# A change to a kernel

A Trainium2 kernel in raw Bass. Each change is traced through the code before it is run; then its result is given, and at the end why.

## The inputs

From the reference program:

~~~python
kernel_name = 'mk_conv_seq_d2_conv_nhwc256_87b617'
~~~

The reference program's inputs, by name, type and shape:

~~~text
x: float32 [4, 64, 64, 256]
L0_conv_norm_g: float32 [256]
L0_conv_norm_b: float32 [256]
L0_conv_in_proj_W: float32 [256, 768]
L0_conv_fwd_xproj_W: float32 [384, 64]
L0_conv_fwd_dt_W: float32 [48, 384]
L0_conv_fwd_dt_b: float32 [384]
L0_conv_fwd_A_log: float32 [384, 8]
L0_conv_fwd_D: float32 [384]
L0_conv_bwd_xproj_W: float32 [384, 64]
L0_conv_bwd_dt_W: float32 [48, 384]
L0_conv_bwd_dt_b: float32 [384]
L0_conv_bwd_A_log: float32 [384, 8]
L0_conv_bwd_D: float32 [384]
L0_conv_dw_kernel: float32 [3, 3, 1, 384]
L0_conv_pw_W: float32 [384, 384]
L0_conv_gate: float32 [384]
L0_conv_out_W: float32 [384, 256]
L0_conv_norm2_g: float32 [256]
L0_conv_norm2_b: float32 [256]
L0_conv_fuse_W1: float32 [256, 512]
L0_conv_fuse_b1: float32 [512]
L0_conv_fuse_W2: float32 [512, 256]
L0_conv_fuse_b2: float32 [256]
L1_conv_Wf: float32 [256, 32]
L1_conv_bf: float32 [32]
L1_conv_Wg: float32 [256, 32]
L1_conv_bg: float32 [32]
L1_conv_Wh: float32 [256, 256]
L1_conv_bh: float32 [256]
L1_conv_Wo: float32 [256, 256]
L1_conv_bo: float32 [256]
L1_conv_gamma: float32 [1]
~~~

## The kernel

This version passes the check below. Parts that the changes do not touch are left out, as marked.

~~~python
from contextlib import ExitStack
import concourse.bass as bass
from concourse import mybir
ALU = mybir.AluOpType
ACT = mybir.ActivationFunctionType
AX = mybir.AxisListType
F32 = mybir.dt.float32
F32R = mybir.dt.float32r
P = 128
B, H, W, C = 4, 64, 64, 256
INNER = 384
STATES = 8
RANK = 48
CK = C // 8
EPS = 1e-5
KB = C // P
CB = INNER // P
TOK = 512
TILES = B * H * W // TOK
PER_IMAGE = H * W // TOK
ROWS = TOK // W
T = 4
SPLIT = 3 * CK
# ... lines 24 to 49 left out
BACK_JOBS = psum_jobs(BACK)
LAG = 1
FRONT_BANKS, BACK_BANKS, DECAY_BANKS = 3, 2, 3
# ... lines 53 to 56 left out
PAIR_LIST = [op for tick in PAIR_OPS for op in tick]
PAIRS = STATES // 2
# ... lines 59 to 62 left out
def exact(k):
    return isinstance(k, int)
# ... lines 65 to 73 left out
    it = iteration_of(tile, step)
# ... lines 75 to 78 left out
    it = iteration_of(tile, step)
    at = jobs_of(it).index(step)
# ... lines 81 to 85 left out
    last = max(j for j in range(len(jobs)) if j % FRONT_BANKS == at)
# ... lines 87 to 94 left out
    at = PAIR_LIST.index(op) + 1
# ... lines 96 to 102 left out
def layer0(nc, keep, x, w, f_d, g_d, v_d, xres_d):
    ctx = ExitStack()
    with ctx:
        def sb(name, shape, dt=F32):
            return ctx.enter_context(nc.sbuf_tensor(name, shape, dt))
        def sem(name):
            return ctx.enter_context(nc.semaphore(name))
        gamma_sb = keep["gamma"]
        ident, ones = keep["ident"], keep["ones"]
# ... lines 112 to 123 left out
        at = iter(range(n_cols))
# ... lines 125 to 139 left out
        res_bc = keep["res_bc"]
# ... lines 141 to 175 left out
        psF = [ctx.enter_context(nc.psum_tensor(f"psF{i}", [P, 512], F32)) for i in range(FRONT_BANKS)]
        psB = [ctx.enter_context(nc.psum_tensor(f"psB{i}", [P, 512], F32)) for i in range(BACK_BANKS)]
        psD = [ctx.enter_context(nc.psum_tensor(f"psD{i}", [P, 512], F32)) for i in range(DECAY_BANKS)]
# ... lines 179 to 210 left out
        apart = sem("apart")
# ... lines 212 to 221 left out
        def iterations(eng, body, after=2):
# ... lines 223 to 247 left out
            def body(k, par, part):
                g = k - 1
                if part in ("all", "front", "noback") and not (exact(k) and k + 2 > TILES - 1):
                    sp.wait_ge(front_full, front_job(k + 1, "xnth"))
                    load_front(k + 2)
                if part in ("all", "tail", "back"):
                    sp.wait_ge(back_dve, emptied(g, "w21")[1])
                    sp.dma_start(xres_d[g], xb[:, :, :]).then_inc(res_stored, 16)
                    sp.wait_ge(fg_ok, g + 1)
                    for dst, r0, parts in ((f_d, 0, (fg_hi, fg_hi, fg_lo)), (g_d, CK, (fg_hi, fg_lo, fg_hi))):
                        for i, src in enumerate(parts):
                            sp.dma_start(dst[g, i * CK:(i + 1) * CK, :],
                                         src[r0:r0 + CK, :].bitcast(F32)).then_inc(fg_stored, 16)
                    if not exact(g) or g < TILES - 1:
                        sp.wait_ge(res_stored, 16 * (g + 1))
                        sp.wait_ge(back_full, back_job(g, "x1t1"))
                        load_back(g + 1)
                    for i in range(2):
                        sp.wait_ge(back_dve, emptied(g, f"v{i}")[1])
                        sp.dma_start(v_d[g, :, 2 * i:2 * i + 2, :], v_st[:, i, :, :].bitcast(F32)).then_inc(v_stored, 16)
# ... lines 268 to 272 left out
        def _(pe):
            def turn(out, in_):
                return pe.transpose(out, in_, ident[:, :])
            def front(step, f, par):
# ... lines 277 to 341 left out
                elif step.startswith("ut"):
# ... lines 343 to 345 left out
                    for cb in range(CB):
                        mm = turn(bank[:, cb * P:(cb + 1) * P], ut[:, cb, t * P:(t + 1) * P])
                mm.then_inc(front_full, 1)
            def back(step, g, par):
# ... lines 350 to 352 left out
                at = BACK_JOBS.index(step)
# ... lines 354 to 361 left out
                if kind == "yt":
                    if i == 0:
                        pe.wait_ge(state_ok, TILE_OPS * (g + 1))
                    for t in range(T):
                        mm = turn(bank[:, t * P:(t + 1) * P], y_tok[:, par, t, i * P:(i + 1) * P])
                elif kind == "out":
                    if i == 0:
                        pe.wait_ge(back_dve, emptied(g, "yt2")[1])
                    for t in range(2):
                        for cb in range(CB):
                            t4 = 2 * i + t
                            mm = pe.matmul(bank[:, t * C:(t + 1) * C], y_ch[:, cb, t4 * P:(t4 + 1) * P],
                                           out_w[:, cb, :], start=cb == 0, stop=cb == CB - 1)
                elif kind == "h2t":
                    if i == 0:
                        pe.wait_ge(stats2_ok, 5 * g + 5)
                    for t in range(T):
                        mm = turn(bank[:, t * P:(t + 1) * P], h2[:, t, i * P:(i + 1) * P])
                elif kind == "w1":
                    if i == 0:
                        pe.wait_ge(back_act, emptied(g, "h2t1")[1])
                    for kb in range(KB):
                        mm = pe.matmul(bank[:, :], w1[:, kb, i * P:(i + 1) * P], xt[:, kb, :],
                                       start=kb == 0, stop=kb == KB - 1)
                elif kind == "w2":
                    if i == 0:
                        pe.wait_ge(back_act, emptied(g, "w13")[1])
                    for t in range(2):
                        for fb in range(2 * KB):
                            t4 = 2 * i + t
                            mm = pe.matmul(bank[:, t * C:(t + 1) * C], hid[:, fb, t4 * P:(t4 + 1) * P],
                                           w2[:, fb, :], start=fb == 0, stop=fb == 2 * KB - 1)
                elif kind == "x1t":
                    if i == 0:
                        pe.wait_ge(back_dve, emptied(g, "w21")[1])
                    for t in range(T):
                        mm = turn(bank[:, t * P:(t + 1) * P], xb[:, t, i * P:(i + 1) * P])
                elif kind == "fg":
                    if i == 0:
                        pe.wait_ge(back_act, emptied(g, "x1t1")[1])
                    for kb in range(KB):
                        mm = pe.matmul(bank[0:2 * CK, :], fg_w[:, kb, :], xt[:, kb, :],
                                       start=kb == 0, stop=kb == KB - 1)
                elif kind == "v":
                    for t in range(2):
                        for kb in range(KB):
                            t4 = 2 * i + t
                            mm = pe.matmul(bank[:, t * C:(t + 1) * C], xt[:, kb, t4 * P:(t4 + 1) * P],
                                           value_w[:, kb, :], start=kb == 0, stop=kb == KB - 1)
                mm.then_inc(back_full, 1)
            def turn_decays(k, par, pair8, j):
                d, pair, n = pair8 // PAIRS, pair8 % PAIRS, j % 2
# ... lines 414 to 425 left out
                for cb in range(CB):
                    mm = turn(psD[j % DECAY_BANKS][:, cb * P:(cb + 1) * P], dec[:, pair8 % 2, n, cb, slot, :])
                mm.then_inc(dec_full, 1)
            def body(k, par, part):
                for tick, todo in ticks(k, part):
                    if part not in ("front", "back"):
                        turn_decays(k, par, tick // 6, tick % 6)
                    for step, tile, where in todo:
                        if where == "back":
                            back(step, tile, 1 - par)
                        else:
                            front(step, tile, 1 - par if where == "next" else par)
            iterations(pe, body)
        @block.scalar
        def _(act):
            def front(step, f, par):
# ... lines 442 to 456 left out
                elif job.startswith("inx"):
# ... lines 458 to 462 left out
                    dst = xp[:, cb, 1 + dr:dr + ROWS:2, 1:W + 1].rearrange("p wr (wc dc) -> p dc wr wc", dc=2)
# ... lines 464 to 483 left out
                elif job.startswith("z"):
# ... lines 485 to 487 left out
                    for dr in range(2):
                        src = xp[:, cb, 1 + dr:dr + ROWS:2, 1:W + 1].rearrange("p wr (wc dc) -> p dc wr wc", dc=2)
                        dst = r_sb[:, cb, dr * 256:(dr + 1) * 256].rearrange(
# ... lines 491 to 536 left out
            def decays(k, pair8):
                q = 2 * PAIRS * k + pair8
                d, pair = pair8 // PAIRS % 2, pair8 % PAIRS
# ... lines 540 to 543 left out
                first = 1 - d
# ... lines 545 to 550 left out
            def body(k, par, part):
                for tick, todo in ticks(k, part):
                    if tick in DECAYS_AT and part != "back":
                        slot = DECAYS_AT.index(tick)
                        if slot == 2 * PAIRS - 1 if part == "front" else part != "tail" or slot < 2 * PAIRS - 1:
                            decays(k, slot + 1)
                    for step, tile, where in todo:
                        if where == "back":
                            back(step, tile, 1 - par)
                        else:
                            front(step, tile, 1 - par if where == "next" else par)
            iterations(act, body)
        @block.gpsimd
        def _(pool):
            def multiply(f, step):
# ... lines 566 to 573 left out
                for dr in range(2):
                    src = xp[:, cb, 1 + dr:dr + ROWS:2, 1:W + 1].rearrange("p wr (wc dc) -> p dc wr wc", dc=2)
                    half = slice(dr * 256, (dr + 1) * 256)
# ... lines 577 to 581 left out
            def body(k, par, part):
                for tick, todo in ticks(k, part):
                    for step, tile, where in todo:
                        if step.startswith("dt"):
                            multiply(tile, step)
                        elif step == "ln2_norm":
                            pool.wait_ge(stats2_ok, 5 * tile + 5)
                            for t in range(T):
                                last = nc.gpsimd.tensor_tensor(xb[:, t, :], xb[:, t, :], b2_bc[:, :], ALU.add)
                            last.then_inc(bias2_ok, 1)
            iterations(pool, body)
        @block.vector
        def _(dve):
# ... lines 595 to 617 left out
            def front(step, f, par):
# ... lines 619 to 628 left out
                elif step.startswith("xnt"):
                    bank = psF[front_bank(f, step)]
                    dve.wait_ge(front_out, front_job(f, step))
                    if step == "xnth":
                        src, at = bank[:, 0:KB * P].rearrange("p (kb h n) -> p kb h n", kb=KB, h=2), slice(TOK // 2, None)
# ... lines 634 to 652 left out
            def back(step, g, par):
# ... lines 654 to 663 left out
                if step == "fg0":
                    dve.wait_ge(fg_high, g + 1)
                    nc.vector.tensor_tensor(fg_lo[0:2 * CK, :], fg_raw[0:2 * CK, :], fg_hi[0:2 * CK, :].bitcast(F32),
                                            ALU.subtract).then_inc(fg_ok, 1)
                    return
                if step.startswith("v"):
                    dve.wait_ge(v_high, 2 * g + i + 1)
                    nc.vector.tensor_tensor(v_st[:, i, :, C:2 * C], bank[:, :].rearrange("p (t c) -> p t c", t=2),
                                            v_st[:, i, :, 0:C].bitcast(F32), ALU.subtract).then_inc(back_dve, 1)
                    return
                dve.wait_ge(back_full, back_job(g, step))
                if step.startswith("yt"):
                    if i == 0:
                        dve.wait_ge(r_ok, CB * g + CB)
                    nc.vector.scalar_tensor_tensor(y_ch[:, i, :], bank[:, :], mix[:, 0, i:i + 1], r_sb[:, i, :],
                                                   ALU.mult, ALU.add).then_inc(y_half, 1)
                    dve.wait_ge(y_half, CB * g + i + 1)
                    nc.vector.tensor_tensor(y_ch[:, i, :], y_ch[:, i, :], q_sb[:, i, :],
                                            ALU.mult).then_inc(back_dve, 1)
                else:
                    half = xb[:, 2 * i:2 * i + 2, :].rearrange("p t c -> p (t c)")
# ... lines 685 to 688 left out
                    nc.vector.tensor_tensor(half, bank[:, :], half, ALU.add).then_inc(back_dve, 1)
            def states(k, par, pair8, j):
                d, pair = pair8 // PAIRS, pair8 % PAIRS
                def scalar(step, n, what):
                    at = 2 * pair + n + (STATES if what == "c" else 0)
                    return bc[:, par, token_of(d, step), d, at:at + 1]
                def done(op):
                    dve.wait_ge(state_ok, state_op(k, d, pair, op))
                def y_before(op):
                    if op[2] == "b":
                        done(op[:2] + "a")
                    elif pair > 0:
                        dve.wait_ge(state_ok, state_op(k, d, pair - 1, op[:2] + "b"))
                    elif d == 1:
                        dve.wait_ge(state_ok, state_op(k, 0, PAIRS - 1, "y3b"))
                def direct_term(j2):
                    t = token_of(d, 3 * j2)
                    coef = direct[:, par, t // 3, d, :]
                    if d == 0:
                        nc.vector.tensor_scalar(y_tok[:, par, t, :], u[:, d, t, :], coef, None,
                                                ALU.mult).then_inc(state_ok, 1)
                    else:
                        nc.vector.scalar_tensor_tensor(y_tok[:, par, t, :], u[:, d, t, :], coef, y_tok[:, par, t, :],
                                                       ALU.mult, ALU.add).then_inc(state_ok, 1)
                for op in PAIR_OPS[j]:
                    step, n = int(op[1]), "ab".index(op[2])
                    p_t, s_t = p_st[:, n, :], s_st[:, n, :]
                    if op[0] == "p":
# ... lines 717 to 732 left out
                        if step == 1:
                            nc.vector.scalar_tensor_tensor(p_t, u[:, d, token_of(d, 0), :], scalar(0, n, "b"), dec_ps,
                                                           ALU.mult, ALU.mult).then_inc(state_ok, 1)
                        else:
                            nc.vector.tensor_tensor(p_t, s_t, dec_ps, ALU.mult).then_inc(state_ok, 1)
                    elif op[0] == "s":
                        done(f"p{step}{op[2]}" if step == 1 else f"y1{op[2]}")
                        nc.vector.scalar_tensor_tensor(s_t, u[:, d, token_of(d, step), :], scalar(step, n, "b"), p_t,
                                                       ALU.mult, ALU.add).then_inc(state_ok, 1)
                    else:
# ... lines 743 to 745 left out
                        if op[2] == "a" and pair == 0 and d == 0 and step < 3:
                            nc.vector.tensor_scalar(y_t, src, scalar(step, n, "c"), None, ALU.mult).then_inc(state_ok, 1)
                        else:
                            y_before(op)
                            nc.vector.scalar_tensor_tensor(y_t, src, scalar(step, n, "c"), y_t,
                                                           ALU.mult, ALU.add).then_inc(state_ok, 1)
# ... lines 752 to 757 left out
            def body(k, par, part):
                late = []
                for tick, todo in ticks(k, part):
                    if part not in ("front", "back"):
                        states(k, par, tick // 6, tick % 6)
                    late.append(todo)
                    due = [late.pop(0)] if len(late) > LAG else []
                    if tick == TICKS - 1:
                        due += late
                    for step, tile, where in sum(due, []):
                        if where == "back":
                            back(step, tile, 1 - par)
                        else:
                            front(step, tile, 1 - par if where == "next" else par)
            iterations(dve, body)
def prepare(nc, w, m):
    ctx = ExitStack()
    with ctx:
        def sem(name):
            return ctx.enter_context(nc.semaphore(name))
        wh, wo, wh_t = (m["hid"][:, i, :].rearrange("p (b c) -> p b c", b=KB) for i in range(3))
        bh_rep = m["hid"][:, 3, 0:KB * P].rearrange("p (b c) -> p b c", b=KB)
        bo_bc = m["hid"][:, 3, KB * P:KB * P + C]
# ... lines 781 to 787 left out
        ident, ones = m["ident"], m["ones"]
        ps, psB, psD = m["psF"], m["psB"], m["psD"]
# ... lines 790 to 799 left out
        loads = [
# ... lines 801 to 807 left out
            (m["gamma_sb"][:, :], w["gamma"].partition_broadcast(P)),
# ... lines 809 to 821 left out
        for cb in range(CB):
            vectors.append((m["taps"][:, cb, :], dw[cb]))
        n_loads = len(loads) + len(vectors)
        with nc.Block() as block:
            @block.sync
            def _(sp):
                for dst, src in loads:
                    sp.dma_start(dst, src).then_inc(loaded, 16)
                for dst, src in vectors:
                    sp.dma_start(dst, src, allow_slow_non_contiguous=True).then_inc(loaded, 16)
                sp.wait_ge(loaded, 16 * n_loads)
            @block.gpsimd
            def _(pool):
                nc.gpsimd.memset(ident[:, :], 0.0).then_inc(built, 1)
                nc.gpsimd.memset(ones[:, :], 1.0)
# ... lines 837 to 840 left out
                nc.gpsimd.affine_select(out=ident[:, :], in_=ident[:, :], compare_op=ALU.not_equal, fill=1.0,
                                        base=0, pattern=[[-1, P]], channel_multiplier=1).then_inc(built, 1)
                nc.gpsimd.memset(m["edge"][:, 0:2 * TILES:2 * PER_IMAGE], 0.0)
                nc.gpsimd.memset(m["edge"][:, 2 * PER_IMAGE - 1:2 * TILES:2 * PER_IMAGE], 0.0).then_inc(built, 1)
            @block.scalar
            def _(act):
# ... lines 847 to 850 left out
                nc.scalar.activation(a_log[:, :, :, :], a_log[:, :, :, :], ACT.Exp).then_inc(act_ok, 1)
            @block.tensor
            def _(pe):
                pe.wait_ge(built, 4)
                pe.wait_ge(loaded, 16 * n_loads)
                for jb in range(KB):
                    for cb in range(KB):
                        mm = pe.transpose(ps[0][:, (jb * KB + cb) * P:(jb * KB + cb + 1) * P],
                                          wh[:, cb, jb * P:(jb + 1) * P], ident[:, :])
                mm.then_inc(pe_ok, 1)
                pe.wait_ge(dve_ok, 1)
                for cb in range(KB):
                    for jb in range(KB):
                        mm = pe.matmul(ps[1][:, cb * C:(cb + 1) * C], wh_t[:, jb, cb * P:(cb + 1) * P], wo[:, jb, :],
                                       start=jb == 0, stop=jb == KB - 1)
                for jb in range(KB):
                    mm = pe.matmul(ps[2][:, 0:C], bh_rep[:, jb, :], wo[:, jb, :], start=jb == 0, stop=jb == KB - 1)
                mm.then_inc(pe_ok, 1)
                pe.wait_ge(split_done, 1)
                for blk in range(2 * CB):
                    for kb in range(KB):
                        mm = pe.matmul(psB[0][:, blk:blk + 1], in_raw[:, kb, blk * P:(blk + 1) * P],
                                       col[:, m["b1_c"][kb]:m["b1_c"][kb] + 1], start=kb == 0, stop=kb == KB - 1)
                for cb in range(CB):
                    for kb in range(KB):
                        at = (cb * KB + kb) * P
                        mm = pe.transpose(psD[at // TOK][:, at % TOK:at % TOK + P], in_g[:, kb, cb * P:(cb + 1) * P],
                                          ident[:, :])
                mm.then_inc(pe_ok, 1)
                pe.wait_ge(split_done, 2)
                for kb in range(KB):
                    for cb in range(CB):
                        mm = pe.matmul(psB[1][:, kb * P:(kb + 1) * P], in_gt[:, cb, kb * P:(kb + 1) * P],
                                       xproj_raw[:, cb, :], start=cb == 0, stop=cb == CB - 1)
                for cb in range(CB):
                    mm = pe.matmul(psD[2][:, 0:1], xproj_raw[:, cb, :], m["in_bias"][:, cb:cb + 1],
                                   start=cb == 0, stop=cb == CB - 1)
                mm.then_inc(pe_ok, 1)
            @block.vector
            def _(dve):
                dve.wait_ge(loaded, 16 * n_loads)
                dve.wait_ge(built, 4)
                for kb in range(KB):
                    c = m["g1_c"][kb]
                    last = nc.vector.tensor_scalar(in_g[:, kb, :], in_raw[:, kb, :], col[:, c:c + 1], None, ALU.mult)
# ... lines 896 to 899 left out
                nc.vector.tensor_tensor(m["in_w"][1][:, :, :], in_g, m["in_w"][0][:, :, :].bitcast(F32), ALU.subtract)
                dve.wait_ge(pe_ok, 1)
                nc.vector.tensor_copy(wh_t[:, :, :].rearrange("p b c -> p (b c)"), ps[0][:, :])
                for jb in range(KB):
                    c = m["bh_c"][jb]
                    last = nc.vector.tensor_scalar(bh_rep[:, jb, :], ones[:, :], col[:, c:c + 1], None, ALU.mult)
# ... lines 906 to 908 left out
                nc.vector.tensor_copy(in_gt[:, 0:2, :], psD[0][:, :].rearrange("p (cb n) -> p cb n", cb=2))
                nc.vector.tensor_copy(in_gt[:, 2, :], psD[1][:, 0:KB * P]).then_inc(split_done, 1)
                dve.wait_ge(pe_ok, 4)
                nc.vector.tensor_copy(m["proj_bias"][:, :], psD[2][:, 0:1])
                xproj_ps = psB[1][:, 0:KB * P].rearrange("p (kb n) -> p kb n", kb=KB)
                nc.vector.tensor_copy(m["xproj_w"][0][:, :, :], xproj_ps).then_inc(split_done_dve, 1)
                dve.wait_ge(split_done_dve, 2)
                nc.vector.tensor_tensor(m["xproj_w"][1][:, :, :], xproj_ps, m["xproj_w"][0][:, :, :].bitcast(F32),
                                        ALU.subtract)
                for cb in range(CB):
                    for tap in range(9):
                        nc.vector.tensor_scalar(m["conv_w"][:, cb, tap, :], ident[:, :],
                                                m["taps"][:, cb, tap:tap + 1], None, ALU.mult)
                dve.wait_ge(act_ok, 1)
                nc.vector.tensor_scalar(m["decay"][:, :, :, :], a_log[:, :, :, :], -1.0, None, ALU.mult)
                nc.vector.tensor_scalar(mix[:, 0, :], mix[:, 0, :], 0.5, None, ALU.mult)
                f0, b0 = m["df_c"][0], m["db_c"][0]
                nc.vector.tensor_tensor(mix[:, 3, :], col[:, f0:f0 + CB], col[:, b0:b0 + CB], ALU.add).then_inc(dve_ok, 1)
                dve.wait_ge(dve_ok, 2)
                nc.vector.tensor_tensor(mix[:, 2, :], mix[:, 3, :], mix[:, 0, :], ALU.mult)
                dve.wait_ge(pe_ok, 2)
                nc.vector.tensor_copy(m["value_w"][:, :, :].rearrange("p b c -> p (b c)"), ps[1][:, :])
                nc.vector.tensor_tensor(bo_bc, bo_bc, ps[2][:, 0:C], ALU.add).then_inc(dve_ok, 1)
                dve.wait_ge(dve_ok, 3)
                nc.vector.tensor_scalar(m["res_bc"][:, :], bo_bc, m["gamma_sb"][:, 0:1], None,
                                        ALU.mult).then_inc(dve_ok, 1)
# ... lines 935 to 945 stand in the diff
        def sb(name, shape, dt=F32):
            return ctx.enter_context(nc.sbuf_tensor(name, shape, dt))
        def ps(name):
            return ctx.enter_context(nc.psum_tensor(name, [P, 512], F32))
        def sem(name):
            return ctx.enter_context(nc.semaphore(name))
# ... lines 952 to 973 stand in the diff
        g_loaded = sem("g_loaded")
        res_loaded = [sem(f"res_loaded{i}") for i in range(2)]
        max_full = sem("max_full")
        max_out = sem("max_out")
# ... lines 978 to 1012 stand in the diff
            def load_keys_max(img):
                sp.dma_start(f_max[0:SPLIT, :, :].bitcast(F32),
                             f_d[bass.ds(img * PER_IMAGE, PER_IMAGE)].rearrange("j r n -> r j n")
# ... lines 1016 to 1022 stand in the diff
            def load_res(c, par):
                sp.dma_start(res[:, par, :, :], xres_d[c]).then_inc(res_loaded[par], 16)
            def store(c, par):
# ... lines 1026 to 1076 stand in the diff
                          start=True, stop=True).then_inc(max_full, 1)
            def spread_max(c):
                pe.wait_ge(max_ok, 4 * c + 2)
                for qt in range(QT):
                    mm = pe.matmul(ps_m[0][:, qt * P:(qt + 1) * P], ones[:, :], diag[:, qt, :], start=True, stop=True)
                mm.then_inc(bcast_ok, 1)
            def scores(c, par, img, m):
                if m == 0:
# ... lines 1085 to 1139 stand in the diff
                dve.wait_ge(max_full, KEYS * c + r + 1)
                qt, kc = r // PER_IMAGE, r % PER_IMAGE
                nc.vector.tensor_reduce(part_max[:, qt, kc:kc + 1], ps_m[r % 2][:, :], AX.X, ALU.max).then_inc(max_out, 1)
            def finish_max(c, what, par):
                if what == 0:
                    dve.wait_ge(max_out, KEYS * (c + 1) + 2)
                    nc.vector.tensor_reduce(row_max[:, :], part_max[:, :, :], AX.X, ALU.max).then_inc(max_ok, 1)
                elif what == 1:
                    dve.wait_ge(max_ok, 4 * c + 1)
                    for qt in range(QT):
                        last = nc.vector.tensor_scalar(diag[:, qt, :], ident[:, :], row_max[:, qt:qt + 1], -1.0,
                                                       ALU.mult, ALU.mult)
                    last.then_inc(max_ok, 1)
                elif what == 2:
                    dve.wait_ge(bcast_ok, c + 1)
                    nc.vector.tensor_copy(max_hi[96:P, :], ps_m[0][96:P, :]).then_inc(max_ok, 1)
                else:
# ... lines 1157 to 1200 stand in the diff
    f_d = nc.dram_tensor("keys_d", [TILES, SPLIT, TOK], F32, kind="Internal").ap()
    g_d = nc.dram_tensor("queries_d", [TILES, SPLIT, TOK], F32, kind="Internal").ap()
    v_d = nc.dram_tensor("values_d", [TILES, P, T, 2 * C], F32, kind="Internal").ap()
    xres_d = nc.dram_tensor("residual_d", [TILES, P, T, C], F32, kind="Internal").ap()
    with ExitStack() as ctx:
        keep = {
            "ident": ctx.enter_context(nc.sbuf_tensor("ident", [P, P], F32)),
            "ones": ctx.enter_context(nc.sbuf_tensor("ones", [P, P], F32)),
            "gamma": ctx.enter_context(nc.sbuf_tensor("gamma_sb", [P, 1], F32)),
            "res_bc": ctx.enter_context(nc.sbuf_tensor("res_bc", [P, C], F32)),
        }
        layer0(nc, keep, x, w, f_d, g_d, v_d, xres_d)
        layer1(nc, keep, f_d, g_d, v_d, xres_d, out)
_L0 = ['norm_g', 'norm_b', 'in_proj_W', 'fwd_xproj_W', 'fwd_dt_W', 'fwd_dt_b', 'fwd_A_log', 'fwd_D', 'bwd_xproj_W',
       'bwd_dt_W', 'bwd_dt_b', 'bwd_A_log', 'bwd_D', 'dw_kernel', 'pw_W', 'gate', 'out_W', 'norm2_g', 'norm2_b',
       'fuse_W1', 'fuse_b1', 'fuse_W2', 'fuse_b2']
_L1 = ['Wf', 'bf', 'Wg', 'bg', 'Wh', 'bh', 'Wo', 'bo', 'gamma']
def kernel(**inputs):
    import numpy as _np
    import concourse.bacc as _bacc
    from concourse import mybir as _mybir
    from concourse.bass_utils import run_bass_kernel_spmd as _run
    nc = _bacc.Bacc("TRN2", target_bir_lowering=False, num_devices=1)
    names = {"x": "x"} | {n: f"L0_conv_{n}" for n in _L0} | {n: f"L1_conv_{n}" for n in _L1}
    arrays, args = {}, {}
    for short, name in names.items():
# ... lines 1227 to 1229 left out
    out = nc.dram_tensor("out_0_dram", (B, H, W, C), F32, kind="ExternalOutput").ap()
# ... lines 1231 to 1233 left out
~~~

## The check

Each version is built for the chip and then run in the instruction-level simulator with its race detector on. The run must end, and the outputs must be finite and agree with the reference within bounds. A version can fail by a data race, a semaphore race, a deadlock, NaN or inf, wrong values, a read of memory that it has not written, or a refusal by the build. The simulator fills memory that was never written with NaN and refuses most reads of bytes that still belong to an earlier tile. The race detector takes semaphore waits and drains, with what follows from them, as order. Queue order serves between TensorE's matmuls and transposes, except in the row-tile case below; on another engine it does not order a compute instruction's write after an earlier compute instruction's read, whatever the distance. It also counts as data races, when nothing orders them, two engines on one PSUM bank and 32-partition quadrant, reads included; two matmuls from different row tiles of one tiling mode into one bank and quadrant; and two Pool instructions in which different Q7 cores both read or both write the same 16 partitions, the cores being counted from each operand's start partition. A wait on an engine's compute instruction covers its earlier compute instructions. Most reads of SBUF or PSUM bytes last written under another tensor's name are refused, padding included.

## Change 1, to the kernel above

~~~diff
--- before.py
+++ after.py
@@ -935,11 +935,15 @@
                 dve.wait_ge(dve_ok, 4)
 KEYS = PER_IMAGE * T
 QT = TOK // P
-MAX_STEPS = 28
+MAX_STEPS = 26
 MAX_AT = {}
 for _r in range(KEYS):
     MAX_AT.setdefault(_r * MAX_STEPS // KEYS, []).append(_r)
 MAX_REDUCE, MAX_DIAGONAL, MAX_SPREAD, MAX_ROWS = MAX_STEPS, MAX_STEPS + 1, MAX_STEPS + 2, MAX_STEPS + 3
+AHEAD = 2
+DEPTH = 4
+SUMS_AT, TURN_AT = 2, (4, 6)
+RES_AT = (4, 8, 12, 16)
 def layer1(nc, keep, f_d, g_d, v_d, xres_d, out):
     ctx = ExitStack()
     with ctx:
@@ -952,22 +956,26 @@
         ident, ones, gamma_sb = keep["ident"], keep["ones"], keep["gamma"]
         f_max = sb("f_max", [P, PER_IMAGE, TOK], F32R)
         f_st = sb("f_st", [P, PER_IMAGE, TOK], F32R)
-        vh = sb("vh", [P, KEYS, C + 2], F32R)
+        vh = sb("vh", [P, KEYS, C], F32R)
         vl = sb("vl", [P, KEYS, C], F32R)
         gq = [sb(f"gq{i}", [P, TOK], F32R) for i in range(2)]
-        probs = sb("probs", [P, 3, TOK])
-        ph = sb("ph", [P, 3, TOK], F32R)
-        pl = sb("pl", [P, 3, TOK], F32R)
+        probs = sb("probs", [P, DEPTH, TOK])
+        ph = sb("ph", [P, DEPTH, TOK], F32R)
+        pl = sb("pl", [P, DEPTH, TOK], F32R)
         part_max = sb("part_max", [P, QT, PER_IMAGE])
         row_max = sb("row_max", [P, QT])
         diag = sb("diag", [P, QT, P])
         max_hi = sb("max_hi", [P, TOK], F32R)
         pick = sb("pick", [P, 1])
         res = sb("res", [P, 2, QT, C])
-        total = sb("total", [P, QT, 1])
-        ps_o = [ps(f"ps_o{i}") for i in range(QT)]
+        sums = sb("sums", [P, TOK])
+        o_ch = sb("o_ch", [P, KB, TOK])
+        total = sb("total", [P, QT])
+        ps_o = [ps(f"ps_o{i}") for i in range(KB)]
         ps_s = [ps(f"ps_s{i}") for i in range(2)]
         ps_m = [ps(f"ps_m{i}") for i in range(2)]
+        ps_a = ps("ps_a")
+        ps_t = ps("ps_t")
         const_ok = sem("const_ok")
         fmax_loaded = sem("fmax_loaded")
         kv_loaded = [sem(f"kv_loaded{j}") for j in range(PER_IMAGE)]
@@ -978,35 +986,59 @@
         max_ok = sem("max_ok")
         bcast_ok = sem("bcast_ok")
         s_full = sem("s_full")
-        exp_ok = sem("exp_ok")
+        ph_ok = sem("ph_ok")
+        probs_ok = sem("probs_ok")
         pl_ok = sem("pl_ok")
-        pv_ok = sem("pv_ok")
+        acc_ok = sem("acc_ok")
+        hi_done = sem("hi_done")
+        lo_done = [sem(f"lo_done{i}") for i in range(KB)]
+        o_out = [sem(f"o_out{i}") for i in range(KB)]
+        sums_out = sem("sums_out")
+        sum_full = sem("sum_full")
         total_ok = sem("total_ok")
+        turn_full = sem("turn_full")
+        turn_out = sem("turn_out")
         res_ok = sem("res_ok")
-        o_out = sem("o_out")
         out_stored = sem("out_stored")
-        apart = sem("apart")
         out_tok = out.rearrange("b (j wr dr) (wc dc) c -> (b j) dr dc wr wc c", wr=ROWS // 2, dr=2, dc=2)
         def chunks(eng, body):
-            with eng.Fori(0, B) as img:
-                with eng.Fori(0, PER_IMAGE // 2) as h:
-                    body(PER_IMAGE * img + 2 * h, 0, img, PER_IMAGE // 2 * img + h)
-                    body(PER_IMAGE * img + 2 * h + 1, 1, img, PER_IMAGE // 2 * img + h)
+            def pair(img, h, at=("mid", "mid")):
+                for par in range(2):
+                    body(PER_IMAGE * img + 2 * h + par, par, img, PER_IMAGE // 2 * img + h, at[par])
+            final = PER_IMAGE // 2 - 1
+            pair(0, 0, ("first", "mid"))
+            with eng.Fori(1, final) as h:
+                pair(0, h)
+            pair(0, final, ("before", "turn"))
+            with eng.Fori(1, B - 1) as img:
+                with eng.Fori(0, final) as h:
+                    pair(img, h)
+                pair(img, final, ("before", "turn"))
+            with eng.Fori(0, final) as h:
+                pair(B - 1, h)
+            pair(B - 1, final, ("late", "last"))
         block = ctx.enter_context(nc.Block())
         @block.gpsimd
         def _(pool):
             for i, (part, value) in enumerate((
                     (f_st[96:P, :, :].bitcast(F32), 0.0), (pick[96:P, :], -1.0), (f_st[96:98, :, :].bitcast(F32), 1.0),
-                    (pick[96:97, :], 0.0), (vh[:, :, C:C + 1].bitcast(F32), 1.0),
-                    (vh[:, :, C + 1:C + 2].bitcast(F32), 0.0))):
+                    (pick[96:97, :], 0.0))):
                 if i:
                     pool.wait_ge(const_ok, i)
                 nc.gpsimd.memset(part, value).then_inc(const_ok, 1)
-            def body(c, par, img, half):
-                pool.wait_ge(res_loaded[par], 16 * (half + 1))
-                for qt in range(QT):
-                    last = nc.gpsimd.tensor_tensor(res[:, par, qt, :], res[:, par, qt, :], keep["res_bc"][:, :], ALU.add)
-                last.then_inc(res_ok, 1)
+            pool.sem_inc(pl_ok, DEPTH)
+            def body(c, par, img, half, at):
+                for m in range(KEYS):
+                    n = KEYS * c + m
+                    pool.wait_ge(probs_ok, n + 1 + AHEAD)
+                    pool.wait_ge(lo_done[1], n + 1)
+                    nc.gpsimd.tensor_tensor(pl[:, m % DEPTH, :], probs[:, m % DEPTH, :],
+                                            ph[:, m % DEPTH, :].bitcast(F32), ALU.subtract).then_inc(pl_ok, 1)
+                    if m in RES_AT:
+                        qt = RES_AT.index(m)
+                        pool.wait_ge(res_loaded[par], 16 * (half + 1))
+                        nc.gpsimd.tensor_tensor(res[:, par, qt, :], res[:, par, qt, :], keep["res_bc"][:, :],
+                                                ALU.add).then_inc(res_ok, 1)
             chunks(pool, body)
         @block.sync
         def _(sp):
@@ -1016,7 +1048,7 @@
                              ).then_inc(fmax_loaded, 16)
             def load_keys_values(img, j):
                 sp.dma_start(f_st[0:SPLIT, j, :].bitcast(F32), f_d[img * PER_IMAGE + j]).then_inc(kv_loaded[j], 16)
-                for part, dst in ((slice(0, C), vh[:, T * j:T * j + T, 0:C]), (slice(C, 2 * C), vl[:, T * j:T * j + T, :])):
+                for part, dst in ((slice(0, C), vh[:, T * j:T * j + T, :]), (slice(C, 2 * C), vl[:, T * j:T * j + T, :])):
                     sp.dma_start(dst.bitcast(F32), v_d[img * PER_IMAGE + j, :, :, part]).then_inc(kv_loaded[j], 16)
             def load_queries(c, par):
                 sp.dma_start(gq[par][0:SPLIT, :].bitcast(F32), g_d[c]).then_inc(g_loaded, 16)
@@ -1026,51 +1058,42 @@
                 for t in range(T):
                     sp.dma_start(out_tok[c, t // 2, t % 2], res[:, par, t, :]).then_inc(out_stored, 16)
             load_keys_max(0)
-            sp.wait_ge(fmax_loaded, 16)
             load_queries(0, 0)
+            load_queries(1, 1)
             for j in range(PER_IMAGE):
                 load_keys_values(0, j)
             load_res(0, 0)
-            def chunk(img, cc, first=False, last=False):
-                c, par = PER_IMAGE * img + cc, cc % 2
-                if first:
-                    sp.wait_ge(max_full, 1)
-                else:
-                    sp.wait_ge(s_full, KEYS * c)
-                load_queries(c if last else c + 1, 1 - par)
-                if not first:
-                    sp.wait_ge(o_out, QT * c + QT)
+            def body(c, par, img, half, at):
+                if at != "first":
+                    sp.wait_ge(turn_out, QT * c + QT)
                     store(c - 1, 1 - par)
                     sp.wait_ge(out_stored, 16 * T * c)
-                if not last:
+                if at != "last":
                     load_res(c + 1, 1 - par)
-            def image(img, last=False):
-                for cc in range(PER_IMAGE):
-                    is_last = last and cc == PER_IMAGE - 1
-                    chunk(img, cc, first=exact_zero(img) and cc == 0, last=is_last)
-                    c = PER_IMAGE * img + cc
-                    if cc == PER_IMAGE - 2 and not last:
-                        sp.wait_ge(max_full, KEYS * (c + 2))
-                        load_keys_max(img + 1)
-                        sp.wait_ge(fmax_loaded, 16 * (img + 2))
-                        sp.sem_inc(apart, 1)
-                    if cc == PER_IMAGE - 1 and not last:
-                        for j in range(PER_IMAGE):
-                            sp.wait_ge(pv_ok, KEYS * c + T * j + T + 3)
-                            load_keys_values(img + 1, j)
-            image(0)
-            with sp.Fori(1, B - 1) as img:
-                image(img)
-            image(B - 1, last=True)
+                if at == "before":
+                    sp.wait_ge(max_full, KEYS * (c + 2))
+                    load_keys_max(img + 1)
+                for j in range(PER_IMAGE - 1 if at == "turn" else 0):
+                    sp.wait_ge(lo_done[1], KEYS * c + T * j + T + DEPTH)
+                    load_keys_values(img + 1, j)
+                if at not in ("late", "last"):
+                    sp.wait_ge(s_full, KEYS * c + KEYS)
+                    load_queries(c + 2, par)
+                if at == "turn":
+                    sp.wait_ge(lo_done[1], KEYS * (c + 1) + DEPTH)
+                    load_keys_values(img + 1, PER_IMAGE - 1)
+            chunks(sp, body)
             c = B * PER_IMAGE - 1
-            sp.wait_ge(o_out, QT * c + 2 * QT)
+            sp.wait_ge(turn_out, QT * c + 2 * QT)
             store(c, 1)
             sp.wait_ge(out_stored, 16 * T * (c + 1))
         @block.tensor
         def _(pe):
-            def scores_max(c, par, r):
+            def scores_max(c, par, r, keys):
                 if r == 0:
                     pe.wait_ge(g_loaded, 16 * (c + 1))
+                    if keys is not None:
+                        pe.wait_ge(fmax_loaded, 16 * (keys + 1))
                 pe.wait_ge(max_out, KEYS * c + r + 1)
                 qt, kc = r // PER_IMAGE, r % PER_IMAGE
                 pe.matmul(ps_m[r % 2][:, :], gq[par][0:SPLIT, qt * P:(qt + 1) * P], f_max[0:SPLIT, kc, :],
@@ -1085,55 +1108,111 @@
                     pe.wait_ge(max_ok, 4 * c + 4)
                 if m % T == 0:
                     pe.wait_ge(kv_loaded[m // T], 48 * (img + 1))
-                if m < 2:
-                    pe.wait_ge(exp_ok, 2 * KEYS * c + 2 * m - 4 + 4)
-                else:
-                    pe.wait_ge(exp_ok, 2 * KEYS * c + 2 * m)
+                pe.wait_ge(probs_ok, KEYS * c + m - 2 + 1 + AHEAD)
                 pe.matmul(ps_s[m % 2][:, :], f_st[:, m // T, m % T * P:(m % T + 1) * P], gq[par][:, :],
                           start=True, stop=True).then_inc(s_full, 1)
-            def values_high(c, m):
-                pe.wait_ge(exp_ok, 2 * KEYS * c + 2 * m + 2 + 4)
+            def values_high(c, m, cb):
+                if cb == 0:
+                    pe.wait_ge(ph_ok, KEYS * c + m + 1)
+                if m == 0:
+                    pe.wait_ge(o_out[cb], c + 1)
+                for v in (vh, vl):
+                    mm = pe.matmul(ps_o[cb][:, :], v[:, m, cb * P:(cb + 1) * P], ph[:, m % DEPTH, :],
+                                   start=m == 0 and v is vh, stop=False)
+                if cb == KB - 1:
+                    mm.then_inc(hi_done, 1)
+            def values_low(c, m, cb):
+                if cb == 0:
+                    pe.wait_ge(pl_ok, KEYS * c + m + 1 + DEPTH)
+                pe.matmul(ps_o[cb][:, :], vh[:, m, cb * P:(cb + 1) * P], pl[:, m % DEPTH, :],
+                          start=False, stop=m == KEYS - 1).then_inc(lo_done[cb], 1)
+            def sum_keys(c):
+                pe.wait_ge(sums_out, c + 2)
+                pe.wait_ge(turn_out, QT * c + QT)
                 for qt in range(QT):
-                    if m == 0:
-                        pe.wait_ge(o_out, QT * c + qt + 1)
-                    lhs = ph[:, m % 3, qt * P:(qt + 1) * P]
-                    pe.matmul(ps_o[qt][:, 0:C + 2], lhs, vh[:, m, :], start=m == 0, stop=False, skip_group_check=True)
-                    pe.matmul(ps_o[qt][:, 0:C], lhs, vl[:, m, :], start=False, stop=False, skip_group_check=True)
-            def values_low(c, m):
-                pe.wait_ge(pl_ok, KEYS * c + m + 1 + 3)
-                for qt in range(QT):
-                    mm = pe.matmul(ps_o[qt][:, 0:C + 2], pl[:, m % 3, qt * P:(qt + 1) * P], vh[:, m, :],
-                                   start=False, stop=m == KEYS - 1, skip_group_check=True)
-                mm.then_inc(pv_ok, 1)
-            def body(c, par, img, half):
-                scores(c, par, img, 0)
-                scores(c, par, img, 1)
+                    mm = pe.matmul(ps_t[:, qt:qt + 1], sums[:, qt * P:(qt + 1) * P], ones[:, 0:1], start=True, stop=True)
+                mm.then_inc(sum_full, 1)
+            def turn_half(c, half):
+                if half == 0:
+                    for cb in range(KB):
+                        pe.wait_ge(o_out[cb], c + 2)
+                    pe.wait_ge(total_ok, 2 * c + 2)
+                else:
+                    pe.wait_ge(turn_out, QT * c + QT // 2 + QT)
+                for i in range(QT // 2):
+                    qt = QT // 2 * half + i
+                    for cb in range(KB):
+                        at = (i * KB + cb) * P
+                        mm = pe.transpose(ps_t[:, at:at + P], o_ch[:, cb, qt * P:(qt + 1) * P], ident[:, :])
+                mm.then_inc(turn_full, 1)
+            def finish(c, m):
+                if m == SUMS_AT:
+                    sum_keys(c)
+                if m in TURN_AT:
+                    turn_half(c, TURN_AT.index(m))
+            def body(c, par, img, half, at):
                 for m in range(KEYS):
-                    values_high(c, m)
-                    if m + 2 < KEYS:
-                        scores(c, par, img, m + 2)
-                    for r in MAX_AT.get(m, []):
-                        scores_max(c + 1, 1 - par, r)
-                    if m == MAX_SPREAD:
-                        spread_max(c + 1)
-                    values_low(c, m)
-            pe.wait_ge(const_ok, 6)
-            pe.sem_inc(pv_ok, 3)
+                    ending = m == KEYS - 1
+                    values_high(c, m, 0)
+                    if at != "first":
+                        finish(c - 1, m)
+                    if m + AHEAD < KEYS:
+                        scores(c, par, img, m + AHEAD)
+                    elif at != "last":
+                        scores(c + 1, 1 - par, img + 1 if at == "turn" else img, m + AHEAD - KEYS)
+                    if at != "last":
+                        for r in MAX_AT.get(m, []):
+                            scores_max(c + 1, 1 - par, r, img + 1 if at == "turn" else None)
+                        if m == MAX_SPREAD:
+                            spread_max(c + 1)
+                    if not ending:
+                        values_high(c, m, 1)
+                    for cb in range(KB):
+                        if ending and cb == 1:
+                            values_high(c, m, 1)
+                        if m > 0:
+                            values_low(c, m - 1, cb)
+                        if ending:
+                            values_low(c, m, cb)
+            pe.wait_ge(const_ok, 4)
+            pe.sem_inc(hi_done, DEPTH)
+            for cb in range(KB):
+                pe.sem_inc(lo_done[cb], DEPTH)
+            pe.sem_inc(turn_full, 2)
             for r in range(KEYS):
-                scores_max(0, 0, r)
+                scores_max(0, 0, r, 0)
             spread_max(0)
+            for m in range(AHEAD):
+                scores(0, 0, 0, m)
             chunks(pe, body)
+            for m in range(TURN_AT[-1] + 1):
+                finish(B * PER_IMAGE - 1, m)
         @block.scalar
         def _(act):
-            act.sem_inc(exp_ok, 4)
-            def body(c, par, img, half):
+            act.sem_inc(probs_ok, AHEAD)
+            act.sem_inc(o_out[0], 1)
+            act.sem_inc(sums_out, 1)
+            def take_sums(c):
+                act.wait_ge(lo_done[0], KEYS * c + KEYS + DEPTH)
+                act.wait_ge(turn_full, 2 * c + 2)
+                nc.scalar.activation(o_ch[:, 0, :], ps_o[0][:, :], ACT.Copy).then_inc(o_out[0], 1)
+                act.wait_ge(acc_ok, KEYS * c + KEYS + DEPTH)
+                if not (exact(c) and c == 0):
+                    act.wait_ge(sum_full, c)
+                nc.scalar.activation(sums[:, :], ps_a[:, :], ACT.Copy).then_inc(sums_out, 1)
+            def body(c, par, img, half, at):
                 for m in range(KEYS):
-                    act.wait_ge(s_full, KEYS * c + m + 1)
-                    act.wait_ge(pl_ok, KEYS * c + m + 1)
-                    nc.scalar.activation(probs[:, m % 3, :], ps_s[m % 2][:, :], ACT.Exp).then_inc(exp_ok, 1)
-                    act.wait_ge(pv_ok, KEYS * c + m + 1)
-                    nc.scalar.activation(ph[:, m % 3, :], ps_s[m % 2][:, :], ACT.Exp).then_inc(exp_ok, 1)
+                    n = KEYS * c + m
+                    if m == AHEAD and at != "first":
+                        take_sums(c - 1)
+                    act.wait_ge(s_full, n + 1)
+                    act.wait_ge(hi_done, n + 1)
+                    act.wait_ge(pl_ok, n + 1)
+                    nc.scalar.activation(ph[:, m % DEPTH, :], ps_s[m % 2][:, :], ACT.Exp).then_inc(ph_ok, 1)
+                    act.wait_ge(acc_ok, n + 1)
+                    nc.scalar.activation(probs[:, m % DEPTH, :], ps_s[m % 2][:, :], ACT.Exp).then_inc(probs_ok, 1)
             chunks(act, body)
+            take_sums(B * PER_IMAGE - 1)
         @block.vector
         def _(dve):
             def reduce_max(c, r):
@@ -1157,44 +1236,71 @@
                     dve.wait_ge(max_ok, 4 * c + 3)
                     nc.vector.scalar_tensor_tensor(gq[par][96:P, :], max_hi[96:P, :].bitcast(F32), pick[96:P, :],
                                                    ps_m[0][96:P, :], ALU.mult, ALU.add).then_inc(max_ok, 1)
-            def low(c, m):
-                dve.wait_ge(exp_ok, 2 * KEYS * c + 2 * m + 2 + 4)
-                dve.wait_ge(pv_ok, KEYS * c + m + 1)
-                nc.vector.tensor_tensor(pl[:, m % 3, :], probs[:, m % 3, :], ph[:, m % 3, :].bitcast(F32),
-                                        ALU.subtract).then_inc(pl_ok, 1)
-            def body(c, par, img, half):
+            def add_keys(c, m):
+                n = KEYS * c + m
+                dve.wait_ge(probs_ok, n + 1 + AHEAD)
+                if m == 0:
+                    dve.wait_ge(sums_out, c + 1)
+                    nc.vector.tensor_copy(ps_a[:, :], probs[:, m % DEPTH, :]).then_inc(acc_ok, 1)
+                else:
+                    dve.wait_ge(acc_ok, n + DEPTH)
+                    nc.vector.tensor_tensor(ps_a[:, :], probs[:, m % DEPTH, :], ps_a[:, :], ALU.add).then_inc(acc_ok, 1)
+            def take_o(c):
+                dve.wait_ge(lo_done[1], KEYS * c + KEYS + DEPTH)
+                dve.wait_ge(turn_full, 2 * c + 2)
+                nc.vector.tensor_copy(o_ch[:, 1, :], ps_o[1][:, :]).then_inc(o_out[1], 1)
+            def invert(c):
+                dve.wait_ge(sum_full, c + 1)
+                if not (exact(c) and c == 0):
+                    dve.wait_ge(turn_out, QT * c + QT)
+                nc.vector.reciprocal(total[:, :], ps_t[:, 0:QT]).then_inc(total_ok, 1)
+                dve.wait_ge(total_ok, 2 * c + 1)
+                nc.vector.tensor_scalar(total[:, :], total[:, :], gamma_sb[:, 0:1], None, ALU.mult).then_inc(total_ok, 1)
+            def write_out(c, par, half):
+                dve.wait_ge(turn_full, 2 * c + half + 1 + 2)
+                if half == 0:
+                    dve.wait_ge(total_ok, 2 * c + 2)
+                    dve.wait_ge(res_ok, QT * c + QT)
+                for i in range(QT // 2):
+                    qt = QT // 2 * half + i
+                    nc.vector.scalar_tensor_tensor(res[:, par, qt, :], ps_t[:, i * C:(i + 1) * C], total[:, qt:qt + 1],
+                                                   res[:, par, qt, :], ALU.mult, ALU.add).then_inc(turn_out, 1)
+            def finish(c, m, par):
+                if m == SUMS_AT:
+                    invert(c)
+                if m in TURN_AT:
+                    write_out(c, par, TURN_AT.index(m))
+            def body(c, par, img, half, at):
+                if at != "first":
+                    take_o(c - 1)
                 for m in range(KEYS):
-                    low(c, m)
-                    for r in MAX_AT.get(m, []):
-                        reduce_max(c + 1, r)
-                    if m == MAX_REDUCE:
-                        finish_max(c + 1, 0, 1 - par)
-                    if m == MAX_DIAGONAL:
-                        finish_max(c + 1, 1, 1 - par)
-                    if m == MAX_ROWS:
-                        finish_max(c + 1, 2, 1 - par)
-                        finish_max(c + 1, 3, 1 - par)
-                dve.wait_ge(pv_ok, KEYS * (c + 1) + 3)
-                for qt in range(QT):
-                    last = nc.vector.reciprocal(total[:, qt, :], ps_o[qt][:, C:C + 1])
-                last.then_inc(total_ok, 1)
-                dve.wait_ge(total_ok, 2 * c + 1)
-                nc.vector.tensor_scalar(total[:, :, 0], total[:, :, 0], gamma_sb[:, 0:1], None,
-                                        ALU.mult).then_inc(total_ok, 1)
-                dve.wait_ge(total_ok, 2 * c + 2)
-                dve.wait_ge(res_ok, c + 1)
-                for qt in range(QT):
-                    nc.vector.scalar_tensor_tensor(res[:, par, qt, :], ps_o[qt][:, 0:C], total[:, qt, :],
-                                                   res[:, par, qt, :], ALU.mult, ALU.add).then_inc(o_out, 1)
+                    if at != "last":
+                        for r in MAX_AT.get(m, []):
+                            reduce_max(c + 1, r)
+                    add_keys(c, m)
+                    if at != "first":
+                        finish(c - 1, m, 1 - par)
+                    if at != "last":
+                        if m == MAX_REDUCE:
+                            finish_max(c + 1, 0, 1 - par)
+                        if m == MAX_DIAGONAL:
+                            finish_max(c + 1, 1, 1 - par)
+                        if m == MAX_ROWS:
+                            finish_max(c + 1, 2, 1 - par)
+                            finish_max(c + 1, 3, 1 - par)
             dve.sem_inc(max_out, 2)
-            dve.sem_inc(pl_ok, 3)
-            dve.sem_inc(o_out, QT)
-            dve.wait_ge(const_ok, 6)
+            dve.sem_inc(acc_ok, DEPTH)
+            dve.sem_inc(o_out[1], 1)
+            dve.sem_inc(turn_out, QT)
+            dve.wait_ge(const_ok, 4)
             for r in range(KEYS):
                 reduce_max(0, r)
             for what in range(4):
                 finish_max(0, what, 0)
             chunks(dve, body)
+            take_o(B * PER_IMAGE - 1)
+            for m in range(TURN_AT[-1] + 1):
+                finish(B * PER_IMAGE - 1, m, 1)
 def exact_zero(v):
     return isinstance(v, int) and v == 0
 def build(nc, x, w, out):
~~~

### Trace

1. The hunks, in order.
   - MAX_STEPS goes 28 to 26; AHEAD, DEPTH, SUMS_AT, TURN_AT and RES_AT are added.
   - `vh` loses its two extra columns. `probs`, `ph` and `pl` go to 4 slots. `sums` and `o_ch` are new. PSUM becomes `ps_o` 2, `ps_s` 2, `ps_m` 2, `ps_a` and `ps_t`.
   - Semaphores are renewed. `chunks` peels images and passes `at`.
   - Pool makes `pl` and adds the residual bias in four parts.
   - SP loads queries two chunks ahead and loses several waits.
   - PE computes transposed output with channels on partitions, sums keys through `ones`, and turns the result through `ps_t`.
   - ACT writes `ph` then `probs`, and evacuates `ps_o[0]` and `ps_a`.
   - DVE accumulates `ps_a`, evacuates `ps_o[1]`, inverts and writes out.

2. Space and operands. PSUM is 2+2+2+1+1 = 8 banks, exactly the eight per partition. SBUF is about 142 KiB, far from the limit. `tensor_tensor(ps_a, probs, ps_a)` and the `write_out` instruction each have one PSUM tensor input. Pool touches only `pl`, `probs`, `ph`, `res`, `res_bc` and constants, all in SBUF. Nothing is illegal here.

3. MAX placement. With r up to 31, 31*26//32 = 25, so the maxima fill steps 0 to 25, then reduce 26, diagonal 27, spread 28 and rows 29. `scores(c + 1, .., 0)` runs on PE at step 30 and waits `max_ok` 4(c+1)+4, which DVE supplies at step 29 after `add_keys(c, 29)`. That needs scores 29, issued at step 27, so there is no cycle.

4. Are the 4-slot rings safe? ACT writes `ph` slot n%4 after `hi_done >= n+1` (4 preset, so high n-4 is done) and `pl_ok >= n+1` (Pool's n-4 is done). `probs` also waits `acc_ok >= n+1`, so DVE's n-4 is done. Pool writes `pl` after `lo_done[1] >= n+1`, which means low n-4 on both halves. For n = 0..3 the presets pass; at n = 4 each wait needs one real increment. Every listed reader is covered.

5. Does `ps_s` rotate safely? `scores` waits `probs_ok >= n+1` with 2 preset, so probs n-2 is done, and the earlier `ph` read on ACT is covered. The `probs_ok` waits of the prologue's scores 0 and 1 pass on presets alone. Closed by that wait.

6. Chunk boundary, c = 1. PE `values_high(1,0,0)` waits `o_out[0] >= 2`, which comes from `take_sums(0)` on ACT at m = 2. ACT first needs (1,0) and (1,1), whose scores were issued at chunk 0 steps 30 and 31. `take_sums(0)` then needs `lo_done[0] >= 36`, reached at the end of PE's chunk 0, and `acc_ok >= 36`, reached by `add_keys(0,31)`. DVE's `add_keys(1,0)` waits `sums_out >= 2`, after `take_sums(0)`. The chain ends without a cycle, and `ps_a` never has DVE and ACT on it together.

7. Accumulation groups. Per `ps_o[cb]`, start is set only on `m == 0 and v is vh`; the vl matmul follows. Lows trail by one step, and step 31 issues lows 30 and 31 for each half. The two groups are in different banks, so neither clears the other's written bits.

8. `ps_t`. `sum_keys(c)` waits `turn_out >= 4c+4`, so all four writes of c-1 are done. `turn_half` 0 waits `total_ok >= 2c+2`, after the reciprocal read the sums. Half 1 waits `turn_out >= 4c+6`, after the first two outputs. The tail repeats steps 0 to 6 for c = 31. Ordered throughout.

9. Key and value reloads at c = 7. j = 0 waits `lo_done[1] >= 224+4+4`, so low 3 is done and earlier PE reads are covered. PE needs `kv_loaded[0] >= 96` at step 30, later than that. `load_keys_max(1)` at c = 6 waits `max_full >= 256`, all maxima through chunk 7; PE now waits `fmax_loaded >= 32`, replacing the removed SP wait. Each `kv_loaded[j]` waits for the whole 48.

10. Residuals. `load_res(c + 1)` follows `store(c - 1)` and its full `out_stored` count; `res_loaded` is per parity. Pool's four adds give `res_ok` 4c+4 before `write_out`. No gap.

11. Queries in steady state. `load_queries(c + 2, par)` waits `s_full >= 32c+32`. That increment comes at step 29 of chunk c, after PE passed `g_loaded >= 16*(c+2)` at step 0. So load c+1 had landed before load c+2 is issued, and gq[par] has no reader left. Is the same true at the start?

12. The prologue reads `load_keys_max(0)`, `load_queries(0, 0)`, `load_queries(1, 1)`, with nothing between. Both query DMAs do `.then_inc(g_loaded, 16)`. PE's first use, `scores_max(0, 0, 0, 0)`, waits `g_loaded >= 16*(0+1)` = 16, plus `fmax_loaded >= 16`, a different semaphore. Both query loads can be in flight, with a total of 32, when the wait tests 16.

13. Does queue order save it? The Trainium skill's DMA page says completion is not FIFO per issuing engine, and that two DMAs in flight sharing a semaphore can pass a wait meant for the first through the second's increments. So 16 may be met in part by load 1's increments, while gq[0] is not fully landed. The old text issued load 1 only after `sp.wait_ge(max_full, 1)`, which follows PE's wait of 16; that wait is gone.

14. Could another wait order gq[0]? `const_ok` comes from Pool, `max_out` from DVE's preset; neither depends on the query DMA. `fmax_loaded` concerns another DMA. Nothing closes the question, so the ambiguity stays.

15. Weighing. Slots, banks, values and progress trace cleanly. The one fault found is at the very start of the second layer: a wait for 16 on `g_loaded` that either of two outstanding DMAs can meet. The unordered read of `gq[0]` is its consequence, but the ambiguous wait itself should be reported first. It is present on every schedule, since both DMAs are issued back to back. The forecast is a semaphore race; a pass remains possible only if completions on one queue are taken as ordered.

Verdict before the run: it fails with a semaphore race (chance of passing: 20 in 100).

### Result

The version failed with a semaphore race.

~~~text
SemaphoreRace: PE (I-12683) waits for semaphore $147 g_loaded >= 16, which can be met by SP (I-11980) (incremented it to 16) and also by SP (I-11981) (incremented it to 32): on hardware the wait may pass after either.
~~~

## Trying a fix

Step 12 found this: I-12683 is PE's prologue wait for 16; SP's I-11980 and I-11981 are likely `load_queries(0, 0)` and `load_queries(1, 1)`. The second needs an order after the first's counted increment, which a wait between them supplies without losing the two-chunk lead.

~~~diff
--- before.py
+++ after.py
@@ -1060,4 +1060,5 @@
             load_keys_max(0)
             load_queries(0, 0)
+            sp.wait_ge(g_loaded, 16)
             load_queries(1, 1)
             for j in range(PER_IMAGE):
~~~

The second load now follows the full increment of the first, so only chunk 0's queries can meet 16. The new wait depends on a load already issued, so it adds no cycle. Later query loads follow PE's earlier waits through `s_full`. The shared counters `kv_loaded`, `fmax_loaded`, `res_loaded` and `out_stored` recount cleanly. What remains is a fault elsewhere that the first report hid, in values or in the peeled loops. Chance of passing: 86 in 100.

The patched version passed the check.

The pass confirms that a wait between the two prologue loads closes the reported race and that no second fault stood behind it in this check; the patched version was not run on a chip. The patch cures the fault. It gives up the overlap of the first query load with the second and with the SP loads issued after it. Moving `load_queries(1, 1)` and the new wait behind `load_res(0, 0)` would hold back fewer loads.

## Why change 1 failed

An increment that a `>=` wait does not count is safe when it is ordered after that wait, or after the increments that the wait counted. The older kernel had the first kind of order, through PE's first maximum; the patched one has the second. The rule for DMAs rests on the Trainium skill's DMA page, as step 13 says. The fault is real on a chip too: PE could read `gq[0]` before all its rows land.

The trace in hindsight. Steps 12 to 14 decided it, and the result confirms their doubt. Step 11 holds: `s_full` reaches 32c+32 with `scores(c, par, img, 31)`, issued at m = 29, and nothing later in chunk c reads `gq[par]`. So only the prologue needed mending. The patched version's pass supports the other closures for the checker only.

To carry over. When a change prefetches one transfer further ahead, check whether two DMAs that increment the same semaphore can now be outstanding when a wait tests for the first alone, especially in the prologue, where a removed wait may have kept them apart.
